# A change to a kernel

A Trainium2 kernel in raw Bass. Each change is traced through the code before it is run; then its result is given, and at the end why.

## The inputs

From the reference program:

~~~python
kernel_name = 'mk_macaron_d1_jaxref_r8_7745a9'
~~~

The reference program's inputs, by name, type and shape:

~~~text
L0_attn_x: float32 [8, 1024, 128]
L0_attn_Wq: float32 [128, 128]
L0_attn_bq: float32 [128]
L0_attn_Wk: float32 [128, 128]
L0_attn_bk: float32 [128]
L0_attn_Wv: float32 [128, 128]
L0_attn_bv: float32 [128]
L0_attn_Wo: float32 [128, 128]
L0_attn_bo: float32 [128]
L0_ffn_wqkv: float32 [2, 128, 1536]
L0_ffn_q_scale: float32 [2, 64]
L0_ffn_k_scale: float32 [2, 64]
L0_ffn_wo: float32 [2, 512, 128]
L0_ffn_ln_g: float32 [2, 128]
L0_ffn_ln_b: float32 [2, 128]
L0_ffn_w1: float32 [2, 128, 682]
L0_ffn_b1: float32 [2, 682]
L0_ffn_w2: float32 [2, 341, 128]
L0_ffn_b2: float32 [2, 128]
~~~

## The kernel

This version passes the check below. Parts that the changes do not touch are left out, as marked.

~~~python
from contextlib import ExitStack
import numpy as np
import concourse.bass as bass
from concourse import mybir
F32 = mybir.dt.float32
BF16 = mybir.dt.bfloat16
ACT = mybir.ActivationFunctionType
ALU = mybir.AluOpType
AX_X = mybir.AxisListType.X
P = 128
HEADS, DH, WIN = 8, 64, 64
INNER = HEADS * DH
HALF = P // 2
DEPTH = 2
LAYERS = 2 * DEPTH
HID = int(P * 4 * 2 / 3)
HID_CHUNKS = [(c, min(P, HID - c)) for c in range(0, HID, P)]
GROUP = 4
# ... lines 19 to 25 stand in the diff
def rotary_tables(n):
    half = np.arange(0, DH, 2, dtype=np.float32)
    inv_freq = (1.0 / (10000.0 ** (half / DH).astype(np.float64))).astype(np.float32)
    t = np.arange(n, dtype=np.float32)
    freqs = (t[:, None] * inv_freq[None, :]).astype(np.float64)
    base = ((half + 0.4 * DH) / (1.4 * DH)).astype(np.float32)
# ... lines 32 to 38 stand in the diff
    return out.astype(np.float32)
def window_masks():
    i = np.arange(P)[:, None] % WIN
# ... lines 42 to 47 left out
        self.L, self.row, self.n, self.m = L, row, n, m
class Group:
    def __init__(self, L, row, n, pairs, i):
        self.L, self.row, self.n, self.pairs, self.i = L, row, n, pairs, i
# ... lines 52 to 54 left out
def wait(engine, semaphore, value):
    if value > 0:
        engine.wait_ge(semaphore, value)
def before(t, k, times=1):
    return times * (t.n + 1 - k)
def macaron(nc, x_in, wq_in, bq_in, wk_in, bk_in, wv_in, bv_in, wo_att_in, bo_in,
            wqkv_in, qs_in, ks_in, wo_in, lng_in, lnb_in, w1_in, b1_in, w2_in, b2_in,
            rot_in, mask_in, id_in, out):
    B, N, D = x_in.shape
    MT = N // P
    NT = B * MT
    NG = NT // GROUP
# ... lines 67 to 71 left out
    with ExitStack() as ctx:
        sb = lambda n, s, dt=F32: ctx.enter_context(nc.sbuf_tensor(n, s, dt))
        sem = lambda n: ctx.enter_context(nc.semaphore(n))
        X = sb("X", [P, NT, D])
        Y = sb("Y", [P, NT, D])
        ident = sb("ident", [P, P])
        neg_half = sb("neg_half", [P, 16])
        ones_row = sb("ones_row", [1, P])
        psum = ctx.enter_context(nc.psum_tensor("psum", [P, 8 * BANK], F32))
        def bank(i, lo=0, hi=BANK, rows=slice(0, P)):
            return psum[rows, i * BANK + lo:i * BANK + hi]
        wqkv = sb("wqkv", [P, 3 * INNER])
        wo = sb("wo", [P, INNER // P, P])
# ... lines 85 to 95 left out
        mask = sb("mask", [P, 2, BANK], BF16)
        ident16 = sb("ident16", [P, P], BF16)
        windows16 = sb("windows16", [P, P], BF16)
# ... lines 99 to 114 stand in the diff
            sb(n, [P, MT]) for n in ("half_even", "half_diff", "half_diff_sq", "spread", "spread_eps"))
        mean, var_eps, rstd = (sb(n, [P, 2, MT]) for n in ("mean", "var_eps", "rstd"))
        hid2 = sb("hid2", [P, 2, GCOLS])
# ... lines 118 to 120 left out
        shared = sb("shared", [P, 10 * N])
        h = shared[:, 0:3 * N].rearrange("p (i m d) -> p i m d", i=3, m=MT)
# ... lines 123 to 135 stand in the diff
        xT = qk_cos[:]
# ... lines 137 to 155 left out
        (ident_in, consts_in, consts_done, wa_in, w1_in_sem, w2_in_sem, scales_in, b1_psum, tables_ready,
# ... lines 157 to 170 stand in the diff
         vo_ready, shift_ready, ones_done, g_scores, th_half_ready, th_full_ready, mix_ready, theta_ready,
         top_ready, bias_ready, g_probs_ready, pT_psum, pT_ready, out_psum, g_rsum_ready, g_o, x_ready) = map(
# ... lines 173 to 176 left out
        vprev_ready = [sem(f"vprev_ready{i}") for i in range(4)]
        h_in = [sem(f"h_in{i}") for i in range(3)]
        heads = lambda t: t.rearrange("p (h d) -> p h d", d=DH)
        def tile_at(L, row):
            return Tile(L, row, L * NT + row, row % MT) if 0 <= row < NT else None
        def group_at(L, row):
            return Group(L, row, L * NG + row, L * NP + row // 2, row % 2) if 0 <= row < NG else None
# ... lines 184 to 187 left out
        def fills(L, g):
            return over(L) and g - NG >= -4
# ... lines 190 to 212 left out
        def pair(L, g, c):
            k = 3 * (g - two_pairs_from(L)) + c
# ... lines 215 to 228 stand in the diff
                return None
# ... lines 230 to 234 left out
        def _(sp):
# ... lines 236 to 277 left out
            def load_global():
                sp.wait_ge(pv_ready, NT * DEPTH)
                for i, t in enumerate((wq_in, wk_in, wv_in, wo_att_in)):
                    sp.dma_start(w_att[:, i, :], t).then_inc(w_in, 16)
                for i, t in enumerate((bq_in, bk_in, bv_in)):
                    sp.dma_start(bias[:, i:i + 1], t.rearrange("(p o) -> p o", o=1)).then_inc(w_in, 16)
                sp.dma_start(bo, bo_in.rearrange("(o p) -> o p", o=1)).then_inc(w_in, 16)
            def store(b):
# ... lines 286 to 292 stand in the diff
                    sp.dma_start(vprev[0:WIN, t.m % 4], lo).then_inc(vprev_ready[t.m % 4], 16)
# ... lines 294 to 319 left out
            sp.dma_start(mask32, mask_in.rearrange("t p c -> p t c")).then_inc(consts_in, 16)
# ... lines 321 to 327 stand in the diff
        @block.gpsimd
# ... lines 329 to 340 stand in the diff
                wait(pool, z_ready, 2 * GROUP * (pairs - 1))
                nc.gpsimd.tensor_tensor(rstd[:, pairs % 2, :], var_eps[:, pairs % 2, :], neg_half[:, 0:MT],
                                        ALU.pow).then_inc(rstd_ready, 1)
            def normalise(T, rows):
# ... lines 345 to 350 left out
                nc.gpsimd.tensor_tensor(ln_rstd[:, q:q + n], ln_rstd[:, q:q + n], neg_half[:, 0:n],
                                        ALU.pow).then_inc(ln_root, 1)
                pool.wait_ge(ln_root, len(units))
                for i, row in enumerate(rows):
                    nc.gpsimd.tensor_scalar(Y[:, row, :], X[:, row, :], ln_moments[:, q + i, 0:1],
# ... lines 356 to 364 stand in the diff
                    deviation(L, 0)
                if s == NT - 1:
                    deviation(L, 1)
            def halves(L, g):
# ... lines 369 to 388 left out
        @block.scalar
# ... lines 390 to 406 stand in the diff
                x = x_bank(t)
                nc.scalar.copy(hT[0:HALF, t.m * P:(t.m + 1) * P], bank(x, 0, P, slice(0, HALF))).then_inc(hT_ready, 1)
# ... lines 409 to 415 stand in the diff
                wait(act, v_psum, before(t, 0))
# ... lines 417 to 423 stand in the diff
                    act.wait_ge(probsT_psum, 2 * t.n + i + 1)
                    wait(act, pv_ready, before(t, 1))
                    nc.scalar.copy(probsT[:, cols], bank(6 + i)).then_inc(probsT_ready, 1)
            def rotated(t):
                wait(act, scores_ready, before(t, 2))
                if t.row == 0 and t.L == DEPTH:
                    act.wait_ge(out_psum, NT)
                act.wait_ge(qkT_psum, 2 * t.n + 1)
                src = bank(0).rearrange("p (c n) -> p c n", n=P)
                nc.scalar.copy(kT[:, (t.m + 1) % 4, :, 0:WIN], src[:, :, WIN:P]).then_inc(kT_ready, 1)
                nc.scalar.copy(kT[:, t.m % 4, :, WIN:KT], src).then_inc(kT_ready, 1)
                act.wait_ge(qkT_psum, 2 * t.n + 2)
                nc.scalar.copy(qT[:, t.m % 2].rearrange("p c n -> p (c n)"), bank(qT_bank(t))).then_inc(qT_ready, 1)
            def normal(t):
                act.wait_ge(zT_psum, t.n + 1)
                wait(act, ag_psum, 3 * t.n)
                nc.scalar.copy(zT, bank(7 if t.row else 0)).then_inc(zT_ready, 1)
            def gated(t, c):
                size = HID_CHUNKS[c][1]
                act.wait_ge(ag_psum, 3 * t.n + c + 1)
                wait(act, hid_ready, 3 * t.n + c - 2)
                if c == 0:
                    act.wait_ge(b1_ready, 2 * t.L + 2)
# ... lines 447 to 478 stand in the diff
                gated(t, 0)
                if new:
                    tokens(new)
# ... lines 482 to 485 left out
                if new:
                    squares(new, 1)
# ... lines 488 to 494 stand in the diff
                for kind, i in first_pieces(L, g):
# ... lines 496 to 511 left out
            def global_slot(k):
                if t := query_at(k - 1):
# ... lines 514 to 519 left out
                    nc.scalar.activation(g_probs[:, q, :], theta[:, q, :], ACT.Exp, bias=bias_top[:, q:q + 1],
                                         scale=0.1).then_inc(g_probs_ready, 1)
# ... lines 522 to 547 left out
        def _(dve):
# ... lines 549 to 565 left out
            def gate_biases(L):
# ... lines 567 to 570 left out
                last = HID_CHUNKS[-1][1]
# ... lines 572 to 586 left out
            def maxima(t):
                for i in range(2):
                    s = bank(3 + i).rearrange("p (h k) -> p h k", k=P)
                    wait(dve, scores_ready, before(t, 0))
                    wait(dve, probs_ready, before(t, 1, 2))
# ... lines 592 to 617 stand in the diff
                wait(dve, sum_ready, before(t, 2))
                wait(dve, qkr_ready, before(t, 2))
# ... lines 620 to 625 left out
            def keys(t):
                dve.wait_ge(sq_ready, 2 * t.n + 2)
                cos_part(t, 1)
                wait(dve, floor_ready, before(t, 1))
                nc.vector.tensor_reduce(ssq[:], sq[:].rearrange("p (h d) -> p h d", d=DH), AX_X,
# ... lines 631 to 638 stand in the diff
            def statistics(L, p):
                pairs = L * NP + p
                hp, q = h[:, pairs % 3], pairs % 2
                dve.wait_ge(h_in[pairs % 3], 48 * (pairs // 3 + 1))
                for m in range(MT):
                    nc.vector.bn_stats(stats[:, m, :], hp[:, m, :]).then_inc(stats_ready, 1)
                dve.wait_ge(stats_ready, MT * (pairs + 1))
# ... lines 646 to 666 left out
            def product(t, c):
                size = HID_CHUNKS[c][1]
                dve.wait_ge(gate_ready, 3 * t.n + c + 1)
                wait(dve, mlp_ready, t.n - 1)
                nc.vector.scalar_tensor_tensor(
                    out=hid[c][0:size, t.i, :], in0=bank(pair(t.L, t.row, c)[0][0], rows=slice(0, size)),
                    scalar=b1g[0:size, 0, c:c + 1], in1=gate[c][0:size, :],
                    op0=ALU.add, op1=ALU.mult).then_inc(hid_ready, 1)
# ... lines 675 to 691 left out
            def residual(t):
                dve.wait_ge(mlp_ready, t.n + 1)
                y = Y[:, t.row * GROUP:(t.row + 1) * GROUP, :].rearrange("p m d -> p (m d)")
                nc.vector.tensor_tensor(y, bank(6), y, ALU.add).then_inc(y_ready, 1)
                if t.L % DEPTH == DEPTH - 1:
                    half_done(t)
            def local_slot(L, s):
# ... lines 699 to 720 stand in the diff
                    keys(t)
# ... lines 722 to 734 left out
                if s == NT - 2:
                    centre(group_at(L, 1))
                if s == NT - 1:
# ... lines 738 to 745 stand in the diff
                if u := group_at(L, g + 1):
                    centre(u)
                if u := group_at(L, g - 2):
# ... lines 749 to 842 left out
            nc.vector.memset(neg_half[:], -0.5).then_inc(consts_done, 1)
            nc.vector.memset(ones_row[:], 1.0).then_inc(consts_done, 1)
# ... lines 845 to 851 stand in the diff
            dve.wait_ge(ident_in, 16)
            nc.vector.tensor_copy(ident16[:], ident[:]).then_inc(consts_done, 1)
# ... lines 854 to 860 left out
            residual(group_at(LAYERS - 1, NG - 2))
            residual(group_at(LAYERS - 1, NG - 1))
        @block.tensor
        def _(pe):
            def gate_offsets(L):
                pe.wait_ge(w1_in_sem, 16 * 9 * (L + 1))
                wait(pe, zT_ready, NG * L)
                if L == DEPTH:
                    pe.wait_ge(vo_ready, 3 * B)
                for half in range(2):
                    for c, (lo, size) in enumerate(HID_CHUNKS):
                        col = half * 3 + c
                        last = nc.tensor.matmul(bank(7, col, col + 1, slice(0, size)),
# ... lines 874 to 907 stand in the diff
                    last = nc.tensor.transpose(bank(7 if t.row else 0, k * P, (k + 1) * P), z[:, t.i, k, :], ident[:])
                last.then_inc(zT_psum, 1)
            def combine(t):
                if t.row == 0:
                    pe.wait_ge(w2_in_sem, 16 * 4 * (t.L + 1))
                pe.wait_ge(hid_ready, 3 * t.n + 3)
                if t.row:
                    pe.wait_ge(y_ready, t.n)
                for k in range(GROUP):
                    for c, (lo, size) in enumerate(HID_CHUNKS):
                        rows = size if c < NC - 1 else size + 1
                        last = nc.tensor.matmul(bank(6, k * P, (k + 1) * P),
                                                hid[c][0:rows, t.i, k * P:(k + 1) * P], w2[0:rows, c, :],
                                                start=(c == 0), stop=(c == NC - 1))
                last.then_inc(mlp_ready, 1)
# ... lines 923 to 929 stand in the diff
                    pe.wait_ge(pT_ready, 2 * NT)
                elif t.row == 0:
                    wait(pe, hid_ready, 3 * NG * t.L)
# ... lines 933 to 941 left out
                for hh in range(4):
                    for i in range(2):
# ... lines 944 to 948 left out
                        last = nc.tensor.matmul(bank(3 + i, hh * P, (hh + 1) * P, slice(WIN, P)), q[:, WIN:P],
                                                k[:, WIN:KT], start=False, stop=True, skip_group_check=True)
                last.then_inc(scores_ready, 1)
            def tokens_transpose(t):
                if t.L % DEPTH == 0:
# ... lines 954 to 963 stand in the diff
                    wait(pe, rot_ready, before(t, 1, 6))
                elif t.L == DEPTH:
                    pe.wait_ge(theta_ready, NT - 1)
# ... lines 967 to 997 stand in the diff
                    pe.wait_ge(wa_in, 32 * (t.L + 1))
                wait(pe, hT_ready, before(t, 0, 2))
                if i == 1:
# ... lines 1001 to 1008 stand in the diff
                    wait(pe, rot_ready, before(t, 1, 6))
                nc.tensor.matmul(bank(i), hT[:, t.m * P:(t.m + 1) * P], wqkv[:, i * INNER:(i + 1) * INNER],
# ... lines 1011 to 1018 stand in the diff
                nc.tensor.matmul(bank(v_bank(t)), hT[:, t.m * P:(t.m + 1) * P], wqkv[:, 2 * INNER:3 * INNER],
# ... lines 1020 to 1052 stand in the diff
                if u := tile_at(t.L, t.row + 2):
                    pe.wait_ge(rot_ready, 6 * u.n + 3)
# ... lines 1055 to 1061 stand in the diff
                last.then_inc(qkT_psum, 1)
# ... lines 1063 to 1072 stand in the diff
                last.then_inc(qkT_psum, 1)
            def local_slot(L, s):
                tile = lambda d: tile_at(L, s + d)
                if s < 0:
                    if t := tile(4):
# ... lines 1078 to 1135 stand in the diff
                t = group_at(L, g)
                new = tile_at(L + 1, g - NG + 4) if fills(L, g) else None
# ... lines 1138 to 1144 left out
                if new:
                    project_qk(new, 0)
                gates(t, 2)
                if new:
# ... lines 1149 to 1155 stand in the diff
                combine(group_at(L, g - 1))
                if fills(L, g) and (u := tile_at(L + 1, g - NG + 2)):
                    keys_transpose(u)
                    queries_transpose(u)
            def prepare(n, kind, i):
                par, b = n % 2, piece_bank(n)
                if kind == "w" and i == 0:
                    pe.wait_ge(w_in, 16 * 8)
                    pe.wait_ge(hid_ready, 3 * (NG * (DEPTH - 1) + two_pairs_from(DEPTH - 1)))
                    for j in range(3):
                        last = nc.tensor.transpose(bank(0, j * P, (j + 1) * P), w_att[:, j, :], ident[:])
# ... lines 1167 to 1176 left out
                elif kind == "x":
# ... lines 1178 to 1184 left out
                    for m in range(4 * i, 4 * i + 4):
                        last = nc.tensor.transpose(bank(b, (m % 4) * P, (m % 4 + 1) * P), Y[:, MT * n + m, :], ident[:])
# ... lines 1187 to 1271 left out
~~~

## The check

Each version is built for the chip and then run in the instruction-level simulator with its race detector on. The run must end, and the outputs must be finite and agree with the reference within bounds. A version can fail by a data race, a semaphore race, a deadlock, NaN or inf, wrong values, a read of memory that it has not written, or a refusal by the build. The simulator fills memory that was never written with NaN and refuses most reads of bytes that still belong to an earlier tile.

## Change 1, to the kernel above

~~~diff
--- before.py
+++ after.py
@@ -19,7 +19,7 @@
 GCOLS = GROUP * P
 QK_SCALE = 8.0
 MASKED = -1e30
-HD1 = DH + 1
+NORM_SCALE = 256.0
 BANK = 512
 KT = WIN + P
 VU = P + 3
@@ -32,7 +32,7 @@
     power = (t - n // 2) / float(WIN // 2)
     scale = base[None, :].astype(np.float64) ** power[:, None].astype(np.float64)
     cos, sin = np.cos(freqs), np.sin(freqs)
-    q, k = QK_SCALE * scale, 1.0 / scale
+    q, k = NORM_SCALE * QK_SCALE * scale, NORM_SCALE / scale
     pair = lambda a, b: np.concatenate([a, b], axis=-1)
     out = np.stack([pair(cos * q, cos * q), pair(cos * k, cos * k),
                     pair(-sin * q, sin * q), pair(-sin * k, sin * k)])
@@ -99,16 +99,21 @@
         hT = sb("hT", [P, MT * P + 1])
         sq = sb("sq", [P, 2 * INNER])
         ssq = sb("ssq", [P, 16])
-        ssq_floor = sb("ssq_floor", [P, 16])
-        rnorm = sb("rnorm", [P, 16])
+        ssq_floor = sb("ssq_floor", [P, 2, 16])
+        least = sb("least", [P, 16])
+        log_ssq = sb("log_ssq", [P, 16])
+        rough = sb("rough", [P, 2, 16])
+        step = sb("step", [P, 3, 16])
+        rnorm = sb("rnorm", [P, 2, 16])
         qk_cos = sb("qk_cos", [P, 2, 2 * INNER])
         qk_sin = sb("qk_sin", [P, 2, 2 * INNER])
         qkr = sb("qkr", [P, 2 * INNER])
         qT = sb("qT", [P, 2, 4, P])
         kT = sb("kT", [P, 4, 4, KT])
-        v = sb("v", [P, 4, HEADS, HD1])
-        vprev = sb("vprev", [P, 4, HEADS, HD1])
+        v = sb("v", [P, 4, HEADS, DH])
+        vprev = sb("vprev", [P, 4, HEADS, DH])
         neg_max = sb("neg_max", [P, HEADS])
+        total_probs = sb("total_probs", [P, HEADS])
         rsum = sb("rsum", [P, HEADS])
         stats = sb("stats", [P, MT, 6])
         half_even, half_diff, half_diff_sq, spread, spread_eps = (
@@ -123,13 +128,12 @@
         z = shared[:, 3 * N:4 * N].rearrange("p (i k d) -> p i k d", i=2, k=GROUP)
         zT = shared[:, 4 * N:4 * N + GCOLS]
         gate2 = shared[:, 4 * N + GCOLS:5 * N]
-        o = shared[:, 5 * N:5 * N + INNER]
         oT = shared[:, 5 * N + INNER:6 * N]
         probsT = shared[:, 6 * N:7 * N]
-        probs = shared[:, 7 * N:8 * N]
+        probs = [shared[:, 7 * N:8 * N], shared[:, 9 * N:10 * N]]
         hid01 = shared[:, 8 * N:10 * N].rearrange("p (i c n) -> p i c n", i=2, c=2)
-        mask32 = probs.rearrange("p (t c) -> p t c", t=2)
-        gate = [probs[:, 0:GCOLS], probs[:, GCOLS:2 * GCOLS], gate2]
+        mask32 = probs[0].rearrange("p (t c) -> p t c", t=2)
+        gate = [probs[0][:, 0:GCOLS], probs[0][:, GCOLS:2 * GCOLS], gate2]
         hid = [hid01[:, :, 0, :], hid01[:, :, 1, :], hid2[:]]
         two = lambda lo: shared[:, lo * N:(lo + 2) * N].rearrange("p (i n) -> p i n", i=2)
         th_half, th_full, theta, g_probs, g_probsT = (two(2 * i) for i in range(5))
@@ -157,14 +161,14 @@
          w1g_ready, b1_ready, staged_T, hT_ready, qk_psum, v_psum, sq_ready, v_ready, ssq_ready, floor_ready,
          rnorm_ready, rot_ready, sum_ready, qkr_ready, qkT_psum, qT_ready, kT_ready,
          scores_ready, max_ready, probs_ready, probsT_psum, probsT_ready,
-         pv_ready, rsum_ready, o_ready, oT_psum, oT_ready, attn_ready, x1_ready,
+         pv_ready, total_ready, rsum_ready, share_ready, log_ready, rough_ready, step_ready, oT_ready, attn_ready, x1_ready,
          stats_ready, var_ready, eps_ready, rstd_ready, z_ready, zT_psum, zT_ready, ag_psum,
          gate_ready, hid_ready, mlp_ready, y_ready, half_ready, zero_row,
          ln_stat, ln_var, ln_eps, ln_root, ln_ready, stored) = map(sem, """ident_in consts_in consts_done wa_in
          w1_in_sem w2_in_sem scales_in b1_psum tables_ready w1g_ready b1_ready staged_T hT_ready qk_psum v_psum
          sq_ready v_ready ssq_ready floor_ready rnorm_ready rot_ready sum_ready qkr_ready
          qkT_psum qT_ready kT_ready scores_ready max_ready probs_ready probsT_psum probsT_ready
-         pv_ready rsum_ready o_ready oT_psum oT_ready attn_ready x1_ready stats_ready
+         pv_ready total_ready rsum_ready share_ready log_ready rough_ready step_ready oT_ready attn_ready x1_ready stats_ready
          var_ready eps_ready rstd_ready z_ready zT_psum zT_ready ag_psum gate_ready hid_ready
          mlp_ready y_ready half_ready zero_row ln_stat ln_var ln_eps ln_root ln_ready stored""".split())
         (w_in, wt_psum, wt_ready, fold_psum, fold_ready, xT_psum, xT_ready, proj_psum, proj_ready, vo_psum,
@@ -215,14 +219,16 @@
             if k >= 0:
                 return ((2, 3), (4, 5))[k % 2], 3 if k < 2 else 2
             if g == 0:
-                return ((0, 1), (4, 6), (0, 1))[c], None
+                return ((0, 1), (4, 3), (0, 1))[c], None
             return ((2, 3), (4, 5), (0, 1))[c], 3
         def x_bank(t):
             return 1 if t.L and t.row < 5 else 6
         def v_bank(t):
-            return 0 if t.L and t.row < 3 else 5
+            return 0 if t.L and t.row < 2 else 5
         def qT_bank(t):
             return 1 if t.L and t.row < 2 else 2
+        def refined(t):
+            return t.L * (NT - 4) + t.row - 4
         def norm_units(L, s):
             lo = 2 * (s + 4) + 6
             if L % DEPTH:
@@ -286,7 +292,7 @@
                 sp.wait_ge(half_ready, NG + 2 * (b + 1))
                 sp.dma_start(out_rows[b], X[:, b * MT:(b + 1) * MT, :]).then_inc(stored, 16)
             def local_slot(L, s):
-                if t := tile_at(L, s + 3):
+                if t := tile_at(L, s + 2):
                     wait(sp, v_ready, before(t, 0))
                     sp.dma_start(vprev[WIN:P, t.m % 4], v[0:WIN, t.m % 4]).then_inc(vprev_ready[t.m % 4], 16)
                     lo = v[WIN:P, (t.m - 1) % 4] if t.m else v[0:WIN, 0]
@@ -321,7 +327,6 @@
             load_gates(0)
             for b in range(2, B):
                 load_rows(b)
-            sp.wait_ge(consts_done, 3)
             program(local_slot, mlp_slot, global_slot)
             store(B - 1)
             sp.wait_ge(stored, 16 * B)
@@ -329,12 +334,32 @@
         def _(pool):
             def root(t):
                 wait(pool, floor_ready, before(t, 0))
-                wait(pool, qkr_ready, before(t, 1))
-                nc.gpsimd.tensor_tensor(rnorm[:], ssq_floor[:], neg_half[:], ALU.pow).then_inc(rnorm_ready, 1)
+                wait(pool, qkr_ready, before(t, 2))
+                nc.gpsimd.tensor_tensor(rnorm[:, t.m % 2, :], ssq_floor[:, t.m % 2, :], neg_half[:],
+                                        ALU.pow).then_inc(rnorm_ready, 1)
+            def refine(t):
+                i, r = refined(t), rough[:, t.m % 2, :]
+                pool.wait_ge(rough_ready, i + 1)
+                nc.gpsimd.tensor_tensor(step[:, 0, :], r, r, ALU.mult).then_inc(step_ready, 1)
+                pool.wait_ge(step_ready, 3 * i + 1)
+                nc.gpsimd.tensor_tensor(step[:, 1, :], step[:, 0, :], ssq_floor[:, t.m % 2, :],
+                                        ALU.mult).then_inc(step_ready, 1)
+                pool.wait_ge(step_ready, 3 * i + 2)
+                nc.gpsimd.tensor_scalar(step[:, 2, :], step[:, 1, :], -0.5, 1.5, ALU.mult,
+                                        ALU.add).then_inc(step_ready, 1)
+                pool.wait_ge(step_ready, 3 * i + 3)
+                wait(pool, qkr_ready, before(t, 2))
+                nc.gpsimd.tensor_tensor(rnorm[:, t.m % 2, :], r, step[:, 2, :], ALU.mult).then_inc(rnorm_ready, 1)
             def total(t):
                 wait(pool, rot_ready, before(t, 0, 6))
                 both = qk_cos[:, t.m % 2, :]
                 nc.gpsimd.tensor_tensor(both, both, qk_sin[:, t.m % 2, :], ALU.add).then_inc(sum_ready, 1)
+            def shares(t):
+                wait(pool, rsum_ready, before(t, 0))
+                for i in range(2):
+                    part = probs[t.m % 2][:, i * BANK:(i + 1) * BANK].rearrange("p (h k) -> p h k", k=P)
+                    nc.gpsimd.tensor_tensor(part, part, rsum[:, 4 * i:4 * i + 4].unsqueeze(2).to_broadcast([P, 4, P]),
+                                            ALU.mult).then_inc(share_ready, 1)
             def deviation(L, p):
                 pairs = L * NP + p
                 wait(pool, eps_ready, pairs + 1)
@@ -356,9 +381,14 @@
                                             ln_rstd[:, q + i:q + i + 1], ALU.subtract, ALU.mult).then_inc(ln_ready, 1)
             units = []
             def local_slot(L, s):
-                if t := tile_at(L, s + 4):
+                if s < 0 and (t := tile_at(L, s + 4)):
                     root(t)
                     total(t)
+                if s >= 1 and (t := tile_at(L, s + 3)):
+                    total(t)
+                    refine(t)
+                if t := tile_at(L, s):
+                    shares(t)
                 if rows := norm_units(L, s):
                     normalise(2 * NT * (L // DEPTH) + rows[0], rows)
                 if s == NT - 3:
@@ -390,17 +420,26 @@
         def _(act):
             def exponents(t, i):
                 act.wait_ge(max_ready, 2 * t.n + i + 1)
-                wait(act, probsT_psum, before(t, 1, 2))
+                wait(act, probsT_psum, before(t, 2, 2))
                 if t.row == 0 and t.L == DEPTH:
                     act.wait_ge(out_psum, NT)
                 for c in range(4 * i, 4 * i + 4):
-                    last = nc.scalar.activation(probs[:, c * P:(c + 1) * P], bank(3 + i, (c % 4) * P, (c % 4 + 1) * P),
+                    last = nc.scalar.activation(probs[t.m % 2][:, c * P:(c + 1) * P],
+                                                bank(3 + i, (c % 4) * P, (c % 4 + 1) * P),
                                                 ACT.Exp, bias=neg_max[:, c:c + 1])
                 last.then_inc(probs_ready, 1)
             def squares(t, i):
                 act.wait_ge(qk_psum, 2 * t.n + i + 1)
                 wait(act, ssq_ready, before(t, 1))
-                nc.scalar.activation(sq[:, i * INNER:(i + 1) * INNER], bank(i), ACT.Square).then_inc(sq_ready, 1)
+                nc.scalar.activation(sq[:, i * INNER:(i + 1) * INNER], bank(i), ACT.Square,
+                                     scale=NORM_SCALE).then_inc(sq_ready, 1)
+            def rough_root(t):
+                i = refined(t)
+                wait(act, floor_ready, before(t, 0))
+                nc.scalar.activation(log_ssq[:], ssq_floor[:, t.m % 2, :], ACT.Ln).then_inc(log_ready, 1)
+                act.wait_ge(log_ready, i + 1)
+                wait(act, rnorm_ready, before(t, 2))
+                nc.scalar.activation(rough[:, t.m % 2, :], log_ssq[:], ACT.Exp, scale=-0.5).then_inc(rough_ready, 1)
             def tokens(t):
                 wait(act, staged_T, before(t, 0))
                 wait(act, v_psum, before(t, MT - 1))
@@ -409,7 +448,7 @@
                 nc.scalar.copy(hT[HALF:P, t.m * P + 1:(t.m + 1) * P + 1],
                                bank(x, 0, P, slice(HALF, P))).then_inc(hT_ready, 1)
             def outputs(t):
-                wait(act, oT_psum, before(t, 0))
+                wait(act, pv_ready, before(t, 0))
                 wait(act, attn_ready, before(t, 1))
                 nc.scalar.copy(oT, bank(5)).then_inc(oT_ready, 1)
             def values(t):
@@ -417,7 +456,7 @@
                 wait(act, pv_ready, before(t, 4))
                 if u := tile_at(t.L, t.row - 3):
                     act.wait_ge(vprev_ready[u.m % 4], 32 * (u.n // 4 + 1))
-                nc.scalar.copy(v[:, t.m % 4, :, 0:DH], heads(bank(v_bank(t)))).then_inc(v_ready, 1)
+                nc.scalar.copy(v[:, t.m % 4], heads(bank(v_bank(t)))).then_inc(v_ready, 1)
             def weights(t):
                 for i in range(2):
                     cols = slice(i * BANK, (i + 1) * BANK)
@@ -447,32 +486,39 @@
                 nc.scalar.activation(gate[c][0:size, :], bank(pair(t.L, t.row, c)[0][1], rows=slice(0, size)),
                                      ACT.Gelu, bias=b1g[0:size, 1, c:c + 1]).then_inc(gate_ready, 1)
             def local_slot(L, s):
+                if s == 0:
+                    nc.scalar.preload_act_table_set("natural_log_exp_and_others")
+                if s <= 0 and (t := tile_at(L, s + 4)):
+                    tokens(t)
                 if t := tile_at(L, s + 4):
-                    tokens(t)
-                if t := tile_at(L, s - 2):
-                    outputs(t)
+                    squares(t, 0)
+                if t := tile_at(L, s):
+                    exponents(t, 0)
+                    exponents(t, 1)
                 if s == NT:
                     gated(group_at(L, 0), 0)
                     gated(group_at(L, 0), 1)
+                if t := tile_at(L, s - 1):
+                    weights(t)
+                if s >= 0 and (t := tile_at(L, s + 5)):
+                    tokens(t)
+                if t := tile_at(L, s + 4):
+                    squares(t, 1)
+                if s < 0 and (t := tile_at(L, s + 2)):
+                    values(t)
+                if t := tile_at(L, s + 2):
+                    rotated(t)
+                if t := tile_at(L, s - 1):
+                    outputs(t)
+                if s >= 0 and (t := tile_at(L, s + 2)):
+                    values(t)
+                if s >= 1 and (t := tile_at(L, s + 3)):
+                    rough_root(t)
+                if s == NT - 2:
+                    normal(group_at(L, 0))
                 if s == NT + 1:
                     gated(group_at(L, 0), 2)
                     normal(group_at(L, 1))
-                if t := tile_at(L, s):
-                    exponents(t, 0)
-                if t := tile_at(L, s + 4):
-                    squares(t, 0)
-                if t := tile_at(L, s):
-                    exponents(t, 1)
-                if t := tile_at(L, s + 3):
-                    values(t)
-                if t := tile_at(L, s + 4):
-                    squares(t, 1)
-                if t := tile_at(L, s):
-                    weights(t)
-                if t := tile_at(L, s + 2):
-                    rotated(t)
-                if s == NT - 2:
-                    normal(group_at(L, 0))
             def mlp_slot(L, g):
                 t = group_at(L, g)
                 new = tile_at(L + 1, g - NG + 4) if fills(L, g) else None
@@ -488,7 +534,7 @@
                 if u := group_at(L, g + 1):
                     normal(u)
                 if fills(L, g):
-                    if u := tile_at(L + 1, g - NG + 3):
+                    if u := tile_at(L + 1, g - NG + 2):
                         values(u)
                     if u := tile_at(L + 1, g - NG + 2):
                         rotated(u)
@@ -592,26 +638,20 @@
                     nc.vector.tensor_reduce(neg_max[:, 4 * i:4 * i + 4], s, AX_X, ALU.max,
                                             negate=True).then_inc(max_ready, 1)
             def sums(t):
-                wait(dve, pv_ready, before(t, 0))
-                wait(dve, o_ready, before(t, 1, 2))
-                for i, bk in enumerate((7, 2)):
-                    pv = bank(bk, 0, 4 * HD1).rearrange("p (h d) -> p h d", d=HD1)
-                    nc.vector.reciprocal(rsum[:, 4 * i:4 * i + 4], pv[:, :, DH]).then_inc(rsum_ready, 1)
-            def shares(t):
-                dve.wait_ge(rsum_ready, 2 * t.n + 2)
-                wait(dve, oT_psum, before(t, 1))
-                for i, bk in enumerate((7, 2)):
-                    pv = bank(bk, 0, 4 * HD1).rearrange("p (h d) -> p h d", d=HD1)
-                    nc.vector.tensor_tensor(
-                        heads(o)[:, 4 * i:4 * i + 4, :], pv[:, :, 0:DH],
-                        rsum[:, 4 * i:4 * i + 4].unsqueeze(2).to_broadcast([P, 4, DH]),
-                        ALU.mult).then_inc(o_ready, 1)
+                for i in range(2):
+                    part = probs[t.m % 2][:, i * BANK:(i + 1) * BANK].rearrange("p (h k) -> p h k", k=P)
+                    dve.wait_ge(probs_ready, 2 * t.n + i + 1)
+                    nc.vector.tensor_reduce(total_probs[:, 4 * i:4 * i + 4], part, AX_X, ALU.add).then_inc(total_ready, 1)
+            def inverse_sums(t):
+                dve.wait_ge(total_ready, 2 * t.n + 2)
+                wait(dve, share_ready, before(t, 1, 2))
+                nc.vector.reciprocal(rsum[:], total_probs[:]).then_inc(rsum_ready, 1)
             def norms(t):
                 wait(dve, rnorm_ready, before(t, 0))
                 wait(dve, sum_ready, before(t, 0))
                 wait(dve, qkT_psum, before(t, 1, 2))
                 nc.vector.tensor_tensor(heads(qkr[:]), heads(qk_cos[:, t.m % 2, :]),
-                                        rnorm[:].unsqueeze(2).to_broadcast([P, 16, DH]),
+                                        rnorm[:, t.m % 2, :].unsqueeze(2).to_broadcast([P, 16, DH]),
                                         ALU.mult).then_inc(qkr_ready, 1)
             def queries(t):
                 dve.wait_ge(sq_ready, 2 * t.n + 1)
@@ -631,8 +671,8 @@
                                         ALU.add).then_inc(ssq_ready, 1)
                 sin_part(t, 1)
                 wait(dve, ssq_ready, before(t, 0))
-                wait(dve, rnorm_ready, before(t, 1))
-                nc.vector.tensor_scalar_max(ssq_floor[:], ssq[:], 1e-24).then_inc(floor_ready, 1)
+                wait(dve, rnorm_ready, before(t, 2))
+                nc.vector.tensor_tensor(ssq_floor[:, t.m % 2, :], ssq[:], least[:], ALU.max).then_inc(floor_ready, 1)
             def add_heads(t):
                 wait(dve, attn_ready, before(t, 0))
                 nc.vector.tensor_tensor(Y[:, t.row, :], bank(3, 0, P), Y[:, t.row, :], ALU.add).then_inc(x1_ready, 1)
@@ -699,22 +739,20 @@
                 if s == 0 and L % DEPTH:
                     residual(group_at(L - 1, NG - 2))
                     residual(group_at(L - 1, NG - 1))
-                if s == NT + 1:
-                    product(group_at(L, 0), 1)
                 if t := tile_at(L, s):
                     maxima(t)
-                if t := tile_at(L, s - 1):
-                    sums(t)
                 if s == NT - 2:
                     centre(group_at(L, 0))
                 if t := tile_at(L, s + 2):
                     norms(t)
-                if t := tile_at(L, s - 1):
-                    shares(t)
                 if t := tile_at(L, s + 4):
                     queries(t)
-                if t := tile_at(L, s - 2):
+                if t := tile_at(L, s):
+                    sums(t)
+                if s <= NT and (t := tile_at(L, s - 2)):
                     add_heads(t)
+                if t := tile_at(L, s):
+                    inverse_sums(t)
                 if s == 0:
                     gate_biases(L)
                 if t := tile_at(L, s + 4):
@@ -738,8 +776,10 @@
                     statistics(L, 1)
                 if s == NT:
                     product(group_at(L, 0), 0)
+                    product(group_at(L, 0), 1)
                 if s == NT + 1:
                     product(group_at(L, 0), 2)
+                    add_heads(tile_at(L, s - 2))
             def mlp_slot(L, g):
                 t = group_at(L, g)
                 new = tile_at(L + 1, g - NG + 4) if fills(L, g) else None
@@ -845,7 +885,7 @@
             dve.wait_ge(loaded[0], 16)
             for lo in (0, 2, 4):
                 moments(lo, range(lo, lo + 2))
-            nc.vector.memset(v[:, :, :, DH:HD1], 1.0).then_inc(consts_done, 1)
+            nc.vector.memset(least[:], NORM_SCALE ** 2 * 1e-24).then_inc(consts_done, 1)
             nc.vector.memset(hT[HALF:P, 0:1], 0.0).then_inc(consts_done, 1)
             nc.vector.memset(h[0:1, :, 0, HALF:P], 0.0).then_inc(consts_done, 1)
             nc.vector.memset(hid2[:], 1.0).then_inc(consts_done, 1)
@@ -874,34 +914,39 @@
                                                 w1[:, half * HID + lo:half * HID + lo + size], lnb[:, 0:1],
                                                 start=True, stop=True)
                 last.then_inc(b1_psum, 1)
-            def gates(t, c):
+            def gates(t, c, halves=(0, 1)):
                 banks, lag = pair(t.L, t.row, c)
                 lo, size = HID_CHUNKS[c]
                 if c == 0:
                     pe.wait_ge(zT_ready, t.n + 1)
-                if t.row == 0 and c == 0:
+                if 0 not in halves:
+                    pass
+                elif t.row == 0 and c == 0:
                     pe.wait_ge(w1g_ready, t.L + 1)
                     pe.wait_ge(rot_ready, 6 * NT * (t.L + 1))
                 elif t.row == 0 and c == 1:
                     pe.wait_ge(probs_ready, 2 * NT * (t.L + 1))
-                    pe.wait_ge(probsT_ready, 2 * NT * (t.L + 1) - 1)
                 elif t.row == 0:
                     pe.wait_ge(hid_ready, 3 * t.n + 1)
+                elif t.row == 1 and c == 0:
+                    pe.wait_ge(hid_ready, 3 * (t.n - 1) + 2)
+                    pe.wait_ge(x1_ready, NT * (t.L + 1))
                 else:
                     pe.wait_ge(hid_ready, 3 * t.n + c + 1 - lag)
-                if t.row == 1 and c == 0:
-                    pe.wait_ge(x1_ready, NT * (t.L + 1))
-                for half in range(2):
+                if t.row == 1 and c == 1:
+                    pe.wait_ge(oT_ready, NT * (t.L + 1))
+                for half in halves:
                     last = nc.tensor.matmul(bank(banks[half], rows=slice(0, size)),
                                             w1g[:, half * HID + lo:half * HID + lo + size], zT,
                                             start=True, stop=True)
-                last.then_inc(ag_psum, 1)
+                if 1 in halves:
+                    last.then_inc(ag_psum, 1)
             def normal_transpose(t):
                 pe.wait_ge(z_ready, GROUP * (t.n + 1))
                 if t.row == 0:
                     pe.wait_ge(kT_ready, 2 * NT * (t.L + 1))
                 elif t.row == 1:
-                    pe.wait_ge(o_ready, 2 * NT * (t.L + 1))
+                    pe.wait_ge(probsT_ready, 2 * NT * (t.L + 1))
                 else:
                     pe.wait_ge(zT_ready, t.n)
                 for k in range(GROUP):
@@ -923,7 +968,6 @@
             def scores(t):
                 wait(pe, qT_ready, before(t, 0))
                 wait(pe, kT_ready, before(t, 0, 2))
-                wait(pe, x1_ready, before(t, 3))
                 wait(pe, probs_ready, before(t, 1, 2))
                 if t.row == 0 and t.L == DEPTH:
                     pe.wait_ge(theta_ready, NT)
@@ -954,10 +998,14 @@
                     pe.wait_ge(ln_ready, 2 * NT * (t.L // DEPTH) + t.row + 1)
                 else:
                     pe.wait_ge(y_ready, (t.L - 1) * NG + t.row // GROUP + 1)
-                if x_bank(t) == 6 and t.row < 5:
+                if x_bank(t) == 6 and t.row < 6:
                     wait(pe, hT_ready, before(t, 1, 2))
+                    if t.L == DEPTH and t.row == 5:
+                        pe.wait_ge(g_o, NT)
+                    elif t.row == 5:
+                        wait(pe, y_ready, NG * t.L)
                 elif x_bank(t) == 6:
-                    wait(pe, probsT_ready, 2 * (t.n - 5) + 1)
+                    wait(pe, probsT_ready, 2 * (t.n - 6) + 1)
                 elif u := tile_at(t.L, t.row - 3):
                     wait(pe, qT_ready, before(u, 0))
                 elif t.row:
@@ -967,31 +1015,21 @@
                 else:
                     wait(pe, hid_ready, 3 * (t.L * NG - 4))
                 nc.tensor.transpose(bank(x_bank(t), 0, P), Y[:, t.row, :], ident[:]).then_inc(staged_T, 1)
-            def heads_transpose(t):
-                wait(pe, o_ready, before(t, 0, 2))
-                if u := tile_at(t.L, t.row + 4):
+            def weigh_values(t):
+                pe.wait_ge(vprev_ready[t.m % 4], 32 * (t.n // 4 + 1))
+                if u := tile_at(t.L, t.row + 3):
                     wait(pe, v_ready, before(u, 0))
                 else:
                     wait(pe, oT_ready, before(t, 1))
-                for c in range(INNER // P):
-                    last = nc.tensor.transpose(bank(5, c * P, (c + 1) * P), o[:, c * P:(c + 1) * P], ident[:])
-                last.then_inc(oT_psum, 1)
-            def weigh_values(t):
-                pe.wait_ge(vprev_ready[t.m % 4], 32 * (t.n // 4 + 1))
-                if u := tile_at(t.L, t.row + 2):
-                    wait(pe, qT_ready, before(u, 0))
-                wait(pe, o_ready, before(t, 1, 2))
                 pe.wait_ge(probsT_ready, 2 * t.n + 2)
-                for h in range(HEADS):
-                    at_h = (h % 2) * BANK + (h // 2) * P
-                    col = (h % 4) * HD1
-                    bk = (7, 2)[h // 4]
-                    nc.tensor.matmul(bank(bk, col, col + HD1, slice(WIN, P)),
-                                     probsT[:, at_h + WIN:at_h + P], v[:, t.m % 4, h, :],
-                                     start=True, stop=True)
-                    last = nc.tensor.matmul(bank(bk, col, col + HD1, slice(0, WIN)),
-                                            probsT[:, at_h:at_h + WIN], vprev[:, t.m % 4, h, :],
-                                            start=True, stop=True)
+                for hh in range(HEADS // 2):
+                    for w, keys in enumerate((vprev, v)):
+                        for i in range(2):
+                            at = i * BANK + hh * P + w * WIN
+                            last = nc.tensor.matmul(bank(5, hh * P + w * WIN, hh * P + (w + 1) * WIN,
+                                                         slice(DH * i, DH * i + DH)),
+                                                    keys[:, t.m % 4, 2 * hh + i, :], probsT[:, at:at + WIN],
+                                                    start=True, stop=True)
                 last.then_inc(pv_ready, 1)
             def project_qk(t, i):
                 if t.row == 0 and i == 0:
@@ -1001,8 +1039,6 @@
                     wait(pe, rot_ready, before(t, 1, 6))
                 elif u := tile_at(t.L, t.row - 3):
                     wait(pe, kT_ready, before(u, 0, 2))
-                elif t.row == 2 and t.L:
-                    wait(pe, v_ready, t.n - 1)
                 elif t.row == 0 and t.L == DEPTH:
                     pe.wait_ge(theta_ready, NT - 1)
                 else:
@@ -1011,8 +1047,8 @@
                                  start=True, stop=True).then_inc(qk_psum, 1)
             def project_v(t):
                 if v_bank(t) == 0:
-                    wait(pe, rot_ready, 6 * (t.n + 1) + 3)
-                elif u := tile_at(t.L, t.row - 5):
+                    wait(pe, rot_ready, 6 * (t.n + 2) + 3)
+                elif u := tile_at(t.L, t.row - 4):
                     wait(pe, oT_ready, before(u, 0))
                 else:
                     wait(pe, v_ready, before(t, 1))
@@ -1020,33 +1056,24 @@
                                  start=True, stop=True).then_inc(v_psum, 1)
             def project_out(t):
                 wait(pe, oT_ready, before(t, 0))
-                if u := tile_at(t.L, t.row + 2):
-                    pe.wait_ge(probs_ready, 2 * u.n + 1)
+                if u := tile_at(t.L, t.row + 3):
+                    wait(pe, qT_ready, before(u, 0))
                 else:
                     wait(pe, x1_ready, before(t, 1))
                 for c in range(INNER // P):
-                    last = nc.tensor.matmul(bank(3, 0, P), oT[:, c * P:(c + 1) * P], wo[:, c, :],
+                    last = nc.tensor.matmul(bank(2, 0, P), oT[:, c * P:(c + 1) * P], wo[:, c, :],
                                             start=(c == 0), stop=(c == INNER // P - 1))
                 last.then_inc(attn_ready, 1)
             def weights_transpose(t, i):
-                pe.wait_ge(probs_ready, 2 * t.n + i + 1)
+                pe.wait_ge(share_ready, 2 * t.n + i + 1)
                 wait(pe, probsT_ready, before(t, 1, 2))
-                if t.row == 0:
-                    if i == 0 and t.L == DEPTH:
-                        pe.wait_ge(g_o, NT)
-                    elif i == 0 and t.L:
-                        wait(pe, y_ready, NG * t.L)
-                    elif i == 0:
-                        pe.wait_ge(hT_ready, before(tile_at(t.L, 4), 0, 2))
-                    else:
-                        pe.wait_ge(b1_ready, 2 * t.L + 2)
-                elif i == 1:
-                    wait(pe, o_ready, before(t, 1, 2))
-                elif u := tile_at(t.L, t.row + 4):
+                if i == 1 and t.row == 0:
+                    pe.wait_ge(b1_ready, 2 * t.L + 2)
+                elif i == 0 and (u := tile_at(t.L, t.row + 5)):
                     wait(pe, hT_ready, before(u, 0, 2))
                 for c in range(4 * i, 4 * i + 4):
                     last = nc.tensor.transpose(bank(6 + i, (c % 4) * P, (c % 4 + 1) * P),
-                                               probs[:, c * P:(c + 1) * P], ident[:])
+                                               probs[t.m % 2][:, c * P:(c + 1) * P], ident[:])
                 last.then_inc(probsT_psum, 1)
             def keys_transpose(t):
                 wait(pe, qkr_ready, before(t, 0))
@@ -1055,7 +1082,7 @@
                 else:
                     wait(pe, kT_ready, before(t, 1, 2))
                 if t.row < 2 and t.L:
-                    pe.wait_ge(v_ready, t.n + 2)
+                    pe.wait_ge(v_ready, t.n + 1)
                 for c in range(4):
                     last = nc.tensor.transpose(bank(0, c * P, (c + 1) * P),
                                                qkr[:, INNER + c * P:INNER + (c + 1) * P], ident[:])
@@ -1063,10 +1090,10 @@
             def queries_transpose(t):
                 if t.row < 2 and t.L:
                     pe.wait_ge(rot_ready, 6 * (t.n + 3))
-                elif t.row < 3:
+                elif t.row < 4:
                     wait(pe, qT_ready, before(t, 1))
-                elif u := tile_at(t.L, t.row - 3):
-                    wait(pe, o_ready, before(u, 0, 2))
+                elif u := tile_at(t.L, t.row - 4):
+                    wait(pe, x1_ready, before(u, 0))
                 for c in range(4):
                     last = nc.tensor.transpose(bank(qT_bank(t), c * P, (c + 1) * P),
                                                qkr[:, c * P:(c + 1) * P], ident[:])
@@ -1078,58 +1105,50 @@
                         tokens_transpose(t)
                         project_qk(t, 0)
                         project_qk(t, 1)
-                    if t := tile(3):
+                    if t := tile(2):
                         project_v(t)
+                        keys_transpose(t)
+                        queries_transpose(t)
+                elif s < NT:
+                    if s == 0:
+                        tokens_transpose(tile(4))
+                        if L % DEPTH:
+                            combine(group_at(L - 1, NG - 1))
+                        if L == 0:
+                            pe.wait_ge(consts_done, 10)
+                    scores(tile(0))
+                    if t := tile(4):
+                        project_qk(t, 0)
+                        project_qk(t, 1)
+                    if t := tile(-2):
+                        project_out(t)
+                    if t := tile(2):
+                        project_v(t)
+                    if s == 0:
+                        gate_offsets(L)
+                    if t := tile(-1):
+                        weights_transpose(t, 0)
+                        weights_transpose(t, 1)
+                    if t := tile(5):
+                        tokens_transpose(t)
                     if t := tile(2):
                         keys_transpose(t)
                         queries_transpose(t)
-                elif s == 0:
-                    tokens_transpose(tile(4))
-                    if L % DEPTH:
-                        combine(group_at(L - 1, NG - 1))
-                    project_qk(tile(4), 0)
-                    if L == 0:
-                        pe.wait_ge(consts_done, 10)
-                    scores(tile(0))
-                    project_v(tile(3))
-                    project_qk(tile(4), 1)
-                    gate_offsets(L)
-                    weights_transpose(tile(0), 0)
-                    weights_transpose(tile(0), 1)
-                    keys_transpose(tile(2))
-                    queries_transpose(tile(2))
-                elif s < NT:
-                    scores(tile(0))
-                    if t := tile(4):
-                        tokens_transpose(t)
-                    if t := tile(-2):
-                        heads_transpose(t)
-                    weigh_values(tile(-1))
-                    if t := tile(4):
-                        project_qk(t, 0)
-                    if t := tile(3):
-                        project_v(t)
-                    if t := tile(4):
-                        project_qk(t, 1)
-                    if t := tile(-2):
-                        project_out(t)
-                    weights_transpose(tile(0), 0)
-                    weights_transpose(tile(0), 1)
-                    if t := tile(2):
-                        keys_transpose(t)
-                        queries_transpose(t)
+                    if t := tile(-1):
+                        weigh_values(t)
                     if s == NT - 2:
                         normal_transpose(group_at(L, 0))
                     if s == NT - 1:
                         gates(group_at(L, 0), 0)
                 elif s == NT:
-                    heads_transpose(tile(-2))
+                    project_out(tile(-2))
                     gates(group_at(L, 0), 1)
+                    weights_transpose(tile(-1), 0)
+                    weights_transpose(tile(-1), 1)
+                    gates(group_at(L, 0), 2, halves=(0,))
                     weigh_values(tile(-1))
-                    project_out(tile(-2))
+                    gates(group_at(L, 0), 2, halves=(1,))
                 else:
-                    heads_transpose(tile(-2))
-                    gates(group_at(L, 0), 2)
                     normal_transpose(group_at(L, 1))
                     project_out(tile(-2))
             def mlp_slot(L, g):
@@ -1149,7 +1168,7 @@
                     project_qk(new, 1)
                 if u := group_at(L, g + 1):
                     normal_transpose(u)
-                if fills(L, g) and (u := tile_at(L + 1, g - NG + 3)):
+                if fills(L, g) and (u := tile_at(L + 1, g - NG + 2)):
                     project_v(u)
                 if len(pieces) > 1:
                     prepare(0, *pieces[1])
~~~

### Trace

1. The hunks, in order.
 - Constants and rotary_tables: NORM_SCALE 256 replaces HD1, and the q and k tables are multiplied by it.
 - Buffers: ssq_floor and rnorm become two-deep; least, log_ssq, rough, step and total_probs are new; v and vprev lose the ones column; o is gone; probs becomes two slots, at 7N and 9N of shared.
 - Semaphores: total, share, log, rough and step are added; o_ready and oT_psum go.
 - Banks: pair for g == 0, c == 1 becomes (4, 3), and v_bank changes its row limit.
 - SP: the vprev copy moves to s+2, and a consts_done wait is dropped.
 - Pool: root, refine, total and shares.
 - ACT: exponents, squares, rough_root, outputs, values and the slot order.
 - DVE: sums, inverse_sums, norms, the floor and the slot order.
 - PE: gates, normal_transpose, scores (its x1_ready wait removed), the transposes, weigh_values into bank 5, the waits of project_qk and project_v, project_out into bank 2, and the slot order.

2. Does NORM_SCALE cancel? Squares use `scale=NORM_SCALE`, so ssq carries 65536 and its inverse root carries 1/256. The tables carry 256, so the product is unchanged. `least` is `NORM_SCALE ** 2 * 1e-24`, the old floor scaled by the same factor. The memset of least takes the place of the ones memset and keeps its increment, so the consts_done count does not change. The arithmetic closes.

3. Is refine right? step0 = r², step1 = r²·ssq, step2 = 1.5 − 0.5·step1, and rnorm = r·step2, a Newton step. step_ready rises 3 per tile, and the waits are 3i+1, 3i+2 and 3i+3. refined(t) for L = 0, row 4 is 0. For L = 1, row 4 it is NT−4, following the NT−4 tiles of the first layer. root covers rows 0..3, which come from s < 0. The counts agree.

4. Could probs slot 1, at 9N..10N, collide with hid01 (8N..10N)? exponents waits on probsT_psum for tile n−2, which protects slot reuse inside the layer. The first product of a layer is at s == NT, behind gates that wait for probs_ready 2·NT. product(·, 0) writes hid[0] for i = 0, which lies in 8N..9N. Group 1 (i = 1) writes 9N..10N later, after weights_transpose(tile NT−1) has been issued and normal_transpose(group 1) has waited on probsT_ready 2·NT. This closes.

5. weigh_values writes bank 5 at partitions 0..63 for i = 0 and 64..127 for i = 1, in 64-column pieces. Head pair hh takes columns 128hh..128hh+127, so the result is already transposed into the layout that oT needs. Each piece is a single matmul with start and stop, and all 64 contraction partitions of v or vprev go with the 64 key rows of probsT. The shapes are sound. Bank 5 is also v_bank; project_v waits on oT_ready of row−4, and weigh_values waits on v_ready of row+3. In slot s those are oT of s−2 and v of s+2, both produced earlier. This closes without a cycle.

6. The output projection now has `last = nc.tensor.matmul(bank(2, 0, P), oT[...], wo[...])` and increments attn_ready. Who reads it? add_heads stands as context: `wait(dve, attn_ready, before(t, 0))`, then `tensor_tensor(Y[:, t.row, :], bank(3, 0, P), Y[:, t.row, :], ALU.add)`. The write moved to bank 2 and the read stayed on bank 3. No other printed line carries the result from bank 2 to bank 3.

7. What is in bank 3 then? For tile 0, in slot s = 2, PE runs scores(2) into banks 3 and 4 and then project_out(0) into bank 2. DVE runs add_heads(0) after sums(2), and so adds the finite scores of tile 2. The values are wrong from the first tile. Is this access also unordered?

8. Middle slot, s = 2: the next writer of bank 3 is scores(3). Before it, PE issues queries_transpose(4), whose row is 4, so it waits on x1_ready for row 0. That orders add_heads(0) before scores(3). The ACT read of bank 3 in exponents(2) is finished when sums(2) has passed probs_ready 2n+2. This slot has no race.

9. Last slots, s = NT−2: add_heads(NT−4) reads bank 3 after sums(NT−2). tile(2) is None on PE, so there is no queries_transpose wait. scores(NT−1) waits only on qT_ready, kT_ready and probs_ready of NT−2. The removed line `wait(pe, x1_ready, before(t, 3))` asked for exactly the x1 of NT−4. The remaining PE waits in that slot are qT_ready and kT_ready again, vprev_ready and share_ready for NT−3, z_ready, and oT_ready and probsT_ready. The shares and oT come from earlier work than this add. z_ready belongs to group 0, whose centre call DVE issues before add_heads. None names this add.

10. s = NT is plainer still. PE does project_out(NT−2), incrementing attn_ready, then gates(group 0, 1) with banks (4, 3). Half 1 writes bank 3. Its waits are only `probs_ready, 2 * NT * (t.L + 1)`, since zT_ready is taken for c == 0 alone. DVE, released by attn_ready, does add_heads(NT−2) and reads bank 3. No wait makes PE hold the gates matmul until x1_ready of NT−2. The Trainium skill's PSUM page says a TensorE write and a VectorE read on one bank and quadrant at once is a collision, and that access must be guarded by semaphore. Both touch the same bytes, columns 0..127.

11. Does a deadlock come first? queries_transpose(s+2) needs add_heads(s−2), which needs norms(s+2), queries(s+4), sums(s) and project_out(s−2). Their PE producers are scores(s), project_qk(s+4) and project_out(s−2), all ahead of it in slot s. project_out needs qT of s+1 and oT of s−2, both from slot s−1 on ACT. No cycle shows.

12. Weighing: the bank that project_out writes and the bank that add_heads reads differ. That gives wrong sums on every tile, and in the last slots of layer 0 the bank 3 read is ordered with neither scores(NT−1) nor the group 0 gates matmul. The race detector is expected to report the unordered PSUM access in the run, before outputs can be compared. Wrong values are the second candidate.

Verdict before the run: it fails with a data race (chance of passing: 3 in 100).

### Result

The version deadlocked.

~~~text
DeadlockException: Deadlock detected!
simulate(): machine quiescent with 9 timeline(s) still parked — deadlock:
  Core 0: ACT waits for PE, PE waits for ACT.
  Core 0: ACT is stuck at I-5637 (TensorCopy, kernel.py:453): pv_ready (Sem131) is 0 and must be >= 1. PE I-32139 (Matmult, kernel.py:1029) would add 1, but comes 16 instructions after I-32123, where PE is stuck; 255 more instructions would add to it.
  Core 0: PE is stuck at I-32123 (EventSemaphore, just before kernel.py:1029): v_ready (Sem116) is 3 and must be >= 4. ACT I-5640 (TensorCopy, kernel.py:459) would add 1, but comes 2 instructions after I-5637, where ACT is stuck; 252 more instructions would add to it.
  Core 0: PL is stuck at I-1183 (TensorTensor, kernel.py:343): rough_ready (Sem136) is 0 and must be >= 1. ACT I-5645 (Activation, kernel.py:442) would add 1, but comes 5 instructions after I-5637, where ACT is stuck; 239 more instructions would add to it.
  Core 0: DVE is stuck at I-19288 (EventSemaphore, just before kernel.py:638): scores_ready (Sem126) is 2 and must be >= 3. PE I-32160 (Matmult, kernel.py:993) would add 1, but comes 35 instructions after I-32123, where PE is stuck; 253 more instructions would add to it.
  Core 0: SP is stuck at I-86 (DMACopy, kernel.py:297): v_ready (Sem116) is 3 and must be >= 4. ACT I-5640 (TensorCopy, kernel.py:459) would add 1
~~~

## Trying a fix

PE is stuck in `weigh_values(0)`: `v_ready` is 3 and must be 4, the `values` of row 3. ACT is stuck in `outputs(0)`: `pv_ready` is 0 and must be 1, which that same `weigh_values` supplies. In slot 1 the changed ACT order calls `outputs(s-1)` before `values(s+2)`, so the two engines wait for each other. Pool, DVE and SP only follow; SP's line is cut. The wait itself is needed, since both results use bank 5, so the repair reorders ACT: row 3's values are drained after `rotated` and before `outputs`. Step 6 also holds: `project_out` writes bank 2 and `add_heads` reads bank 3. The waits `qT_ready` of row+3 and `x1_ready` of row-4 belong to bank 2, so the reader must move there.

~~~diff
--- before.py
+++ after.py
@@ -509,8 +509,8 @@
                 if t := tile_at(L, s + 2):
                     rotated(t)
+                if s >= 0 and (t := tile_at(L, s + 2)):
+                    values(t)
                 if t := tile_at(L, s - 1):
                     outputs(t)
-                if s >= 0 and (t := tile_at(L, s + 2)):
-                    values(t)
                 if s >= 1 and (t := tile_at(L, s + 3)):
                     rough_root(t)
@@ -676,5 +676,5 @@
             def add_heads(t):
                 wait(dve, attn_ready, before(t, 0))
-                nc.vector.tensor_tensor(Y[:, t.row, :], bank(3, 0, P), Y[:, t.row, :], ALU.add).then_inc(x1_ready, 1)
+                nc.vector.tensor_tensor(Y[:, t.row, :], bank(2, 0, P), Y[:, t.row, :], ALU.add).then_inc(x1_ready, 1)
             def statistics(L, p):
                 pairs = L * NP + p
~~~

`values(s+2)` needs `project_v(s+2)`, whose bank 5 wait is `oT_ready` of s-2 from the previous slot, and `pv_ready` of s-2, also earlier, so the cycle opens. With the read on bank 2, `queries_transpose` and `project_out` order reuse through `x1_ready`, and group 1's gates wait for all of it. No count or space changes. The risk is a fault in later slots or layers that the early deadlock hid, perhaps in left-out lines; a pass is more likely than not. Chance of passing: 77 in 100.

The patched version passed the check.

The patched version passed: the `outputs`/`weigh_values` cycle is gone, and no later fault shows. It was not run on a chip. Neither hunk was run alone, so the bank 2 read, though the printed code calls for it, is not proven separately. The patch cures the fault and removes no wait. It gives up the changed ACT order, in which `outputs(s-1)` came before `values(s+2)`. No other printed place needs mending.

## Why change 1 failed

A wait cannot be met by an increment queued behind an instruction that needs, directly or through other engines, a result which the waiting engine gives only after that wait. The Trainium skill's hang page names unsatisfiable semaphore waits as a cause, and its PSUM page makes ACT's queue strict FIFO.

Before the change `weigh_values` wrote banks 7 and 2. Bank 5 was written by `heads_transpose(tile(-2))`, whose `v_ready` wait named row+4, tile s+2, and ACT had copied those values one slot earlier, as `values` then ran for s+3.

A chip would hang too: the cycle lies in the program's own waits.

The trace in hindsight. Step 5 went wrong. It said of the `v_ready` and `oT_ready` waits "both produced earlier", then "This closes without a cycle." For `weigh_values(tile(-1))`, row+3 is tile s+2, whose `values` runs on ACT in the same slot. Writing slot 1 in ACT order beside PE order shows the cycle before any run. Step 5 also miscounted the contraction: `keys[:, ...]` and `probsT[:, at:at + WIN]` span all 128 partitions, and 64 is the number of output rows and columns of each piece; this slip did not cause the failure. Step 4 named the wrong wait for the first product: `product(·, 0)` stands behind `gates(·, 0)`, which waits for `zT_ready`, `w1g_ready` and `rot_ready`, and only the `c == 1` gates wait for `probs_ready` 2·NT. That slip did no harm either, since `hid[0]` with i = 0 lies outside both slots of `probs`.

Step 11 tested only the chain through `queries_transpose` and not the `outputs`/`weigh_values` pair, so its "No cycle shows" was false. Step 12 then expected a last-slot race and named no hang, although the program stops in slot 1.

Steps 6 and 7 found a real second fault in the code: `project_out` writes bank 2 while `add_heads` reads bank 3. The patched version moves the read to bank 2, which also takes away the bank 3 race of steps 9 and 10. No run showed the wrong values or that race; the deadlock came first.

To carry over. When the instructions of a slot are reordered or their waits change, write each engine's order for every kind of slot, the first and last included. Check that no wait needs an increment placed behind an instruction that needs, directly or through other engines, something this engine gives only after the wait.
